# Splitting the gated-FFN SiLU between the Vector and GpSimd engines, with a scaled gate copy from the Scalar engine and rescheduled up, bias and down-projection work

A Trainium2 kernel in raw Bass, reviewed for correctness before it was run.

## The reference

~~~python
import numpy as np
import jax
import jax.numpy as jnp
def _softmax(x, axis=-1):
    return jax.nn.softmax(x, axis=axis)
def _gelu(x):
    return jax.nn.gelu(x, approximate=True)
def _silu(x):
    return jax.nn.silu(x)
def _sigmoid(x):
    return jax.nn.sigmoid(x)
def _layernorm(x, axis=-1, eps=1e-05):
    m = jnp.mean(x, axis=axis, keepdims=True)
    v = jnp.var(x, axis=axis, keepdims=True)
    return (x - m) / jnp.sqrt(v + eps)
def _scatter_add(tgt, idx, src, axis=0):
    return tgt.at[idx].add(src)
def _segment_sum(src, seg, n):
    return jax.ops.segment_sum(src, seg, n)
kernel_name = 'mk_xattn_ffn_d1_seqx_r4_017173'
def setup_inputs(seed: int=0):
    np.random.seed(seed)
    _w = jnp.asarray
    def _rec_inputs():
        import jax
        import jax.numpy as jnp
        _rk = jax.random.key(seed)
        x = 7.22e-05 + 1 * jax.random.normal(jax.random.fold_in(_rk, 1), (16, 256, 256), jnp.float32)
        _lenS = 256 - jax.random.randint(jax.random.fold_in(_rk, 7), (16,), 0, max(1, 256 // 4) + 1, jnp.int32)
        _lenS2 = 256 - jax.random.randint(jax.random.fold_in(_rk, 8), (16,), 0, max(1, 256 // 4) + 1, jnp.int32)
        _ctx_1024P = jax.random.normal(jax.random.fold_in(_rk, 11), (16, 16, 256), jnp.float32)
        _ctx_1024c = jax.random.dirichlet(jax.random.fold_in(_rk, 511), 0.3 * jnp.ones((16,), jnp.float32), (16, 256))
        _ctx_1024t = jnp.einsum('bsk,bkd->bsd', _ctx_1024c, _ctx_1024P)
        _ctx_1024t = _ctx_1024t * jax.lax.rsqrt(jnp.mean(jnp.square(_ctx_1024t)) + 1e-12) * 0.953939
        ctx_1024 = 4.13588e-05 + 0.999923 * (_ctx_1024t + 0.3 * jax.random.normal(jax.random.fold_in(_rk, 611), (16, 256, 256), jnp.float32))
        return (x, ctx_1024)
    x, ctx_1024 = _rec_inputs()
    def _L0_xattn_setup():
        import jax, jax.numpy as jnp
        import numpy as np
        from jax import lax
        NUM_HEADS = 16
        DIM = 256
        BATCH = 4
        SEQ = 512
        key = jax.random.key(seed)
        ks = jax.random.split(key, 12)
        f32 = jnp.float32
        q = jax.random.normal(ks[0], (BATCH, SEQ, DIM), dtype=f32)
        k = jax.random.normal(ks[1], (BATCH, SEQ, DIM), dtype=f32)
        v = jax.random.normal(ks[2], (BATCH, SEQ, DIM), dtype=f32)
        lim = 1.0 / np.sqrt(DIM)
        Wi = jax.random.uniform(ks[3], (DIM, DIM), minval=-lim, maxval=lim, dtype=f32)
        bi = jax.random.uniform(ks[4], (DIM,), minval=-lim, maxval=lim, dtype=f32)
        Wg = jax.random.uniform(ks[5], (DIM, DIM), minval=-lim, maxval=lim, dtype=f32)
        bg = jax.random.uniform(ks[6], (DIM,), minval=-lim, maxval=lim, dtype=f32)
        Wo = jax.random.uniform(ks[7], (DIM, DIM), minval=-lim, maxval=lim, dtype=f32)
        bo = jax.random.uniform(ks[8], (DIM,), minval=-lim, maxval=lim, dtype=f32)
        A = jax.random.normal(ks[9], (DIM, DIM), dtype=f32) * 0.1
        Bm = jax.random.normal(ks[10], (DIM, DIM), dtype=f32) * 0.1
        decay = jnp.full((1, NUM_HEADS, 1), 0.9, dtype=f32)
        return dict(q=q, k=k, v=v, Wi=Wi, bi=bi, Wg=Wg, bg=bg, A=A, Bm=Bm, Wo=Wo, bo=bo, decay=decay)
    _L0_xattn_all = _L0_xattn_setup()
    _L0_xattn_in = {k: v for k, v in _L0_xattn_all.items() if k in ('Wi', 'bi', 'Wg', 'bg', 'A', 'Bm', 'Wo', 'bo', 'decay')}
    del _L0_xattn_all
    def _L0_ffn_setup():
        import jax, jax.numpy as jnp
        import numpy as np
        HIDDEN = 256
        INNER = 1024
        def _weight_quant(w):
            scale = 1.0 / jnp.clip(jnp.mean(jnp.abs(w)), 1e-05)
            wq = jnp.clip(jnp.round(w * scale), -1.0, 1.0) / scale
            return w + jax.lax.stop_gradient(wq - w)
        def _act_quant(x):
            scale = 127.0 / jnp.clip(jnp.max(jnp.abs(x), axis=-1, keepdims=True), 1e-05)
            xq = jnp.clip(jnp.round(x * scale), -128.0, 127.0) / scale
            return x + jax.lax.stop_gradient(xq - x)
        def _bitlinear(x, w):
            return jnp.einsum('bsi,oi->bso', _act_quant(x), _weight_quant(w))
        key = jax.random.key(seed)
        k0, k1, k2, k3 = jax.random.split(key, 4)
        x = jax.random.normal(k0, (4, 512, HIDDEN), dtype=jnp.float32)
        w_gate = jax.random.normal(k1, (INNER, HIDDEN), dtype=jnp.float32) / np.sqrt(HIDDEN)
        w_up = jax.random.normal(k2, (INNER, HIDDEN), dtype=jnp.float32) / np.sqrt(HIDDEN)
        w_down = jax.random.normal(k3, (HIDDEN, INNER), dtype=jnp.float32) / np.sqrt(INNER)
        return {'x': x, 'w_gate': w_gate, 'w_up': w_up, 'w_down': w_down}
    _L0_ffn_all = _L0_ffn_setup()
    _L0_ffn_in = {k: v for k, v in _L0_ffn_all.items() if k in ('w_gate', 'w_up', 'w_down')}
    del _L0_ffn_all
    return {'x': x, 'ctx_1024': ctx_1024, 'L0_xattn_Wi': _L0_xattn_in['Wi'], 'L0_xattn_bi': _L0_xattn_in['bi'], 'L0_xattn_Wg': _L0_xattn_in['Wg'], 'L0_xattn_bg': _L0_xattn_in['bg'], 'L0_xattn_A': _L0_xattn_in['A'], 'L0_xattn_Bm': _L0_xattn_in['Bm'], 'L0_xattn_Wo': _L0_xattn_in['Wo'], 'L0_xattn_bo': _L0_xattn_in['bo'], 'L0_xattn_decay': _L0_xattn_in['decay'], 'L0_ffn_w_gate': _L0_ffn_in['w_gate'], 'L0_ffn_w_up': _L0_ffn_in['w_up'], 'L0_ffn_w_down': _L0_ffn_in['w_down']}
def reference(x, ctx_1024, L0_xattn_Wi, L0_xattn_bi, L0_xattn_Wg, L0_xattn_bg, L0_xattn_A, L0_xattn_Bm, L0_xattn_Wo, L0_xattn_bo, L0_xattn_decay, L0_ffn_w_gate, L0_ffn_w_up, L0_ffn_w_down):
    import jax
    import jax.numpy as jnp
    def _L0_xattn_ref(q, k, v, Wi, bi, Wg, bg, A, Bm, Wo, bo, decay):
        import jax, jax.numpy as jnp
        import numpy as np
        from jax import lax
        NUM_HEADS = 16
        DIM = 256
        BATCH = 4
        SEQ = 512
        B, S, D = q.shape
        H = decay.shape[1]
        hd = D // H
        qh = jnp.moveaxis(q.reshape(B, S, H, hd), 1, 0)
        kh = jnp.moveaxis(k.reshape(B, S, H, hd), 1, 0)
        vh = jnp.moveaxis(v.reshape(B, S, H, hd), 1, 0)
        def step(carry, xs):
            r, state = carry
            qt, kt, vt = xs
            r = decay * r + kt * vt
            retained = (qt * r).reshape(B, D)
            inp = retained @ Wi.T + bi
            gate = jax.nn.sigmoid(inp @ Wg.T + bg)
            blended = gate * state + (1.0 - gate) * inp
            state = jnp.tanh(blended @ A.T + inp @ Bm.T)
            out = state @ Wo.T + bo
            return ((r, state), out)
        r0 = jnp.zeros((B, H, hd), dtype=q.dtype)
        s0 = jnp.zeros((B, D), dtype=q.dtype)
        _, outs = lax.scan(step, (r0, s0), (qh, kh, vh))
        return jnp.moveaxis(outs, 0, 1)
    def _L0_ffn_ref(x, w_gate, w_up, w_down):
        import jax, jax.numpy as jnp
        import numpy as np
        HIDDEN = 256
        INNER = 1024
        def _weight_quant(w):
            scale = 1.0 / jnp.clip(jnp.mean(jnp.abs(w)), 1e-05)
            wq = jnp.clip(jnp.round(w * scale), -1.0, 1.0) / scale
            return w + jax.lax.stop_gradient(wq - w)
        def _act_quant(x):
            scale = 127.0 / jnp.clip(jnp.max(jnp.abs(x), axis=-1, keepdims=True), 1e-05)
            xq = jnp.clip(jnp.round(x * scale), -128.0, 127.0) / scale
            return x + jax.lax.stop_gradient(xq - x)
        def _bitlinear(x, w):
            return jnp.einsum('bsi,oi->bso', _act_quant(x), _weight_quant(w))
        gate = jax.nn.silu(_bitlinear(x, w_gate))
        up = _bitlinear(x, w_up)
        return _bitlinear(gate * up, w_down)
    x = x + _L0_xattn_ref(_layernorm(x, axis=-1), ctx_1024, ctx_1024, L0_xattn_Wi, L0_xattn_bi, L0_xattn_Wg, L0_xattn_bg, L0_xattn_A, L0_xattn_Bm, L0_xattn_Wo, L0_xattn_bo, L0_xattn_decay)
    x = x + _L0_ffn_ref(_layernorm(x, axis=-1), L0_ffn_w_gate, L0_ffn_w_up, L0_ffn_w_down)
    return x
_drawn_inputs = setup_inputs
def setup_inputs(seed=0):
    import zlib
    import numpy as np
    out = dict(_drawn_inputs(seed))
    spreads = {'L0_xattn_decay': (0.8999999761581421, 0.2)}
    factors = {'L0_xattn_bi': 25.561, 'L0_xattn_bg': 38.838}
    for name, (base, spread) in spreads.items():
        noise = np.random.default_rng([zlib.crc32(name.encode()), seed]).standard_normal(out[name].shape)
        drawn = base * np.exp(spread * noise) if base else spread * noise
        out[name] = jnp.asarray(drawn.astype(out[name].dtype))
    for name, factor in factors.items():
        out[name] = (out[name] * factor).astype(out[name].dtype)
    return out
~~~

## The kernel before

This version passed the check below.

Parts that the change does not touch are left out, as marked.

~~~python
from contextlib import ExitStack
import concourse.bass as bass
from concourse import mybir
F32 = mybir.dt.float32
BF16 = mybir.dt.bfloat16
F16 = mybir.dt.float16
ALU = mybir.AluOpType
ACT = mybir.ActivationFunctionType
AX = mybir.AxisListType
P = 128
BATCH, SEQ, DIM, INNER = 16, 256, 256, 1024
STEPS = P // BATCH
TILES = SEQ // STEPS
KB = DIM // P
JB = INNER // P
HALF = INNER // 2
QUARTER = INNER // 4
LAST = STEPS - 1
LN_EPS = 1e-5
CLIP = 1e-5
QMAX = 127.0
KEPT_UNIT = 4096.0
A_PARTS = 3
SILU_PARTS = ((0,), (1,), (2, 3))
MAX_PARTS = ((0,), (1,), (2, 3))
MAGIC = 12582912.0
F16_MAGIC = 1536.0
F16_BITS = 0x6600
MAGIC_16 = MAGIC + F16_BITS
DOWN_BLOCKS = ((), (), (0,1), (2,), (3, 4, 5, 6, 7))
KEPT_ON_VECTOR = 3
UNROLLED = 4
SUM_AT = ((-1, 4), (-1, 6), (0, 0), (0, 2), (0, 5), (0, 6))
TOTAL_AT = ((0, 0), (0, 3), (0, 7))
CAST_AT = ((0, 4), (0, 7), (1, 0), (1, 2), (1, 4), (2, 2))
WEIGHTS_AT = {
    (0, 1): (("mean", 0),), (0, 2): (("inverse", 0), ("round", 0)), (0, 3): (("clamp", 0), ("round", 1)),
    (0, 4): (("clamp", 1), ("mean", 1)), (0, 5): (("inverse", 1),), (0, 6): (("round", 2), ("clamp", 2)),
    (0, 7): (("round", 3),), (1, 0): (("clamp", 3), ("mean", 2)), (1, 1): (("inverse", 2), ("round", 4)),
    (1, 3): (("clamp", 4),), (1, 6): (("round", 5),), (1, 7): (("clamp", 5),),
}
FIRST_PHASE, FIRST_STEADY, FIRST_DRAINING, END_PHASE = -3, 5, TILES - 3, TILES + 3
def gated_recurrence_ffn(nc, x, ctx_t, wi, bi, wg, bg, a, bm, wo, bo, decay, w_gate, w_up, w_down, out):
    with ExitStack() as stack:
        def sb(name, shape, dt=F32):
            return stack.enter_context(nc.sbuf_tensor(name, shape, dt))
        def pair(name, shape, dt=F32):
            return [sb(f"{name}{n}", shape, dt) for n in range(2)]
        def bank(name, dt=F32):
            return stack.enter_context(nc.psum_tensor(name, [P, 2048 // (4 if dt == F32 else 2)], dt))
        def sem(name):
            return stack.enter_context(nc.semaphore(name))
        def sems(name, n):
            return [sem(f"{name}{k}") for k in range(n)]
        wi_sb, wg_sb, a_sb, bm_sb, wo_sb = (sb(n, [P, KB, DIM]) for n in ("wi_sb", "wg_sb", "a_sb", "bm_sb", "wo_sb"))
# ... lines 56 to 70 left out
        decay_mask = sb("decay_mask", [P, KB, BATCH, STEPS + 1])
        x_in = pair("x_in", [P, DIM])
        ctx_in = pair("ctx_in", [P, KB, BATCH, STEPS])
        scan_in = sb("scan_in", [P, KB, BATCH, STEPS + 1])
        r_run = sb("r_run", [P, KB, BATCH, STEPS + 1])
# ... lines 76 to 79 left out
        gate = sb("gate", [P, KB, STEPS, BATCH])
        scaled_gate = pair("scaled_gate", [P, KB, STEPS, BATCH])
        cand = sb("cand", [P, KB, P])
        kept = sb("kept", [P, KB, BATCH])
        kept_hi, kept_lo = sb("kept_hi", [P, KB, BATCH], F16), sb("kept_lo", [P, KB, BATCH], F16)
        state = pair("state", [P, KB, STEPS, BATCH])
        x_res = pair("x_res", [P, DIM])
        x2 = pair("x2", [P, DIM])
        stats_seen = sb("stats_seen", [P, 1])
        stats2, mv2, var2, rstd2 = sb("stats2", [P, 6]), sb("mv2", [P, 2]), sb("var2", [P, 1]), sb("rstd2", [P, 1])
        y = sb("y", [P, DIM])
        y_max, y_step, y_scale = sb("y_max", [P, 1]), sb("y_step", [P, 1]), sb("y_scale", [P, 1])
        y_round = sb("y_round", [P, DIM])
        yq_t = sb("yq_t", [P, KB, P], BF16)
        gu_step = pair("gu_step", [P, 2])
        sig = sb("sig", [P, INNER])
        h = sb("h", [P, INNER])
        h_max = sb("h_max", [P, len(MAX_PARTS)])
        h_top, h_clip, h_inv, h_scale = (sb(n, [P, 1]) for n in ("h_top", "h_clip", "h_inv", "h_scale"))
        d_step = pair("d_step", [P, 1])
        h_round = sb("h_round", [P, INNER])
        hq_t = sb("hq_t", [P, JB, P], BF16)
        x_out = pair("x_out", [P, DIM])
        z_bank = [bank(f"z_bank{n}") for n in range(2)]
        front, down_bank = bank("front"), bank("down_bank")
        g_bank, u_bank = [bank(f"g_bank{n}") for n in range(2)], [bank(f"u_bank{n}") for n in range(2)]
        z = [zb[:, 0:DIM].rearrange("p (k t b) -> p k t b", k=KB, b=BATCH) for zb in z_bank]
        xn_t = front[:, 0:DIM].rearrange("p (k t b) -> p k t b", k=KB, b=BATCH)
        inp_ps = front[:, DIM:2 * DIM].rearrange("p (k n) -> p k n", k=KB)
        gate_ps = front[:, 0:DIM].rearrange("p (k n) -> p k n", k=KB)
        h_t = front[:, :].bitcast(F16).rearrange("p (j n) -> p j n", j=JB)
        wo_ps = [zb[:, DIM:2 * DIM] for zb in z_bank]
        y_t = g_bank[0][:, :].bitcast(F16)[:, 0:DIM].rearrange("p (k n) -> p k n", k=KB)
        down_ps = down_bank[:, 0:DIM]
        def w_half(matrices, m, half):
            return matrices[m][:, half * INNER:(half + 1) * INNER]
        def low_half(rounded):
            return rounded[:, :].bitcast(F16).rearrange("p (n two) -> p n two", two=2)[:, :, 0]
        attn_w = sems("attn_w", 5)
        decay_loaded, small_w = sem("decay_loaded"), sem("small_w")
        ffn_w = sems("ffn_w", 3)
        x_loaded, ctx_loaded, res_loaded, stored = (sems(n, 2) for n in ("x_loaded", "ctx_loaded", "res_loaded", "stored"))
        pool_const, ident_zero, ident_done, mask_zero, mask_done, state_zero = (
            sem(n) for n in ("pool_const", "ident_zero", "ident_done", "mask_zero", "mask_done", "state_zero"))
# ... lines 124 to 127 left out
        stats1_done, mv1_done, var1_done, rstd1_done, xn_done = (
            sem(n) for n in ("stats1_done", "mv1_done", "var1_done", "rstd1_done", "xn_done"))
        xn_t_done, ret_done, wi_done, inp_done, wg_done, gate_done, scaled_gate_done, cand_done, bm_done, ac_done = (
            sem(n) for n in ("xn_t_done", "ret_done", "wi_done", "inp_done", "wg_done", "gate_done", "scaled_gate_done", "cand_done", "bm_done", "ac_done"))
        hi_done, kept_done, lo_done, z_done, state_done = (
            sems(n, STEPS) for n in ("hi_done", "kept_done", "lo_done", "z_done", "state_done"))
        bo_added, wo_done, x2_done, stats2_done, mv2_done, var2_done, rstd2_done = (
            sem(n) for n in ("bo_added", "wo_done", "x2_done", "stats2_done", "mv2_done", "var2_done", "rstd2_done"))
        y_done, y_max_done, y_step_done, y_scale_done, gu_step_done, y_round_done, y_t_done, yq_t_done = (
            sem(n) for n in ("y_done", "y_max_done", "y_step_done", "y_scale_done", "gu_step_done", "y_round_done",
                             "y_t_done", "yq_t_done"))
        g_done, u_done, sig_done = (sems(n, 2) for n in ("g_done", "u_done", "sig_done"))
        silu_done = sems("silu_done", len(SILU_PARTS))
        h_max_done = sems("h_max_done", len(MAX_PARTS))
        up_done = sems("up_done", 4)
        h_top_done, h_clip_done, h_inv_done, h_scale_done, d_step_done, h_round_done = (
            sem(n) for n in ("h_top_done", "h_clip_done", "h_inv_done", "h_scale_done", "d_step_done", "h_round_done"))
        h_t_done, hq_t_done, down_done, x2_copied, out_done = (
            sem(n) for n in ("h_t_done", "hq_t_done", "down_done", "x2_copied", "out_done"))
        def active(tile):
            base, off = tile
            return not isinstance(base, int) or 0 <= base + off < TILES
        def after(eng, semaphore, tile, back_by=0):
            base, off = tile
            count = base + (off + 1 - back_by)
            if isinstance(count, int):
                count = min(count, TILES)
            if not isinstance(count, int) or count > 0:
                eng.wait_ge(semaphore, count)
# ... lines 157 to 177 left out
        def kept_parts(eng, ops, tile, s):
            ops.tensor_tensor(kept[:, :, :], state_before(eng, tile, s), scaled_gate[tile[1] % 2][:, :, s, :],
                              ALU.mult).then_inc(kept_done[s], 1)
            after(eng, kept_done[s], tile)
            after(eng, hi_done[s], tile)
# ... lines 183 to 185 left out
        def _(sp):
# ... lines 187 to 194 left out
            def phase(base, off):
# ... lines 196 to 204 left out
                if isinstance(base, int) and off == FIRST_PHASE + 1:
                    sp.dma_start(bi_sb[:, :], bi).then_inc(small_w, 16)
                    sp.dma_start(bg_sb[:, :], bg).then_inc(small_w, 16)
                    sp.dma_start(bo_sb[:, :], bo.to_broadcast([P, DIM])).then_inc(small_w, 16)
                if active(now):
                    after(sp, x2_done, now, 2)
                    sp.dma_start(x_res[off % 2][:, :], x[base + off, :, :]).then_inc(res_loaded[off % 2], 16)
                if active(stored_tile):
# ... lines 213 to 216 left out
            for b in range(2):
                sp.wait_ge(stored[b], 16 * TILES // 2)
        @block.gpsimd
        def _(pool):
            nc.gpsimd.memset(minus_half[:, :], -0.5)
            nc.gpsimd.memset(eps[:, :], LN_EPS)
            nc.gpsimd.memset(ones[:, :], 1.0).then_inc(pool_const, 1)
            nc.gpsimd.memset(ident[:, :], 0.0).then_inc(ident_zero, 1)
            pool.wait_ge(ident_zero, 1)
            nc.gpsimd.affine_select(out=ident[:, :], in_=ident[:, :], compare_op=ALU.not_equal, fill=1.0, base=0,
                                    pattern=[[-1, P]], channel_multiplier=1).then_inc(ident_zero, 1)
            pool.wait_ge(ident_zero, 2)
            nc.gpsimd.tensor_copy(ident_f16[:, :], ident[:, :]).then_inc(ident_done, 1)
            pool.wait_ge(pool_const, 1)
            def reciprocal_root(rstd, var, mv, mv_ready, var_ready, rstd_ready, norm_read, tile):
                after(pool, mv_ready, tile)
                after(pool, norm_read, tile, 1)
                nc.gpsimd.tensor_tensor(var[:, :], mv[:, 1:2], eps[:, :], ALU.add).then_inc(var_ready, 1)
                after(pool, var_ready, tile)
                nc.gpsimd.tensor_tensor(rstd[:, :], var[:, :], minus_half[:, :], ALU.pow).then_inc(rstd_ready, 1)
            def phase(base, off):
                b = off % 2
                norm_tile, now, back_tile, h_tile = (base, off + 3), (base, off), (base, off - 1), (base, off - 2)
                for s in range(STEPS):
                    if s == KEPT_ON_VECTOR and active(back_tile):
                        reciprocal_root(rstd2, var2, mv2, mv2_done, var2_done, rstd2_done, y_done, back_tile)
                    if active(now) and s != KEPT_ON_VECTOR:
                        if s == 0:
                            after(pool, scaled_gate_done, now)
                        kept_parts(pool, nc.gpsimd, now, s)
                    if s == 4 and active(h_tile):
                        after(pool, x2_done, h_tile)
                        after_dma(pool, stored, h_tile, 2)
                        nc.gpsimd.tensor_tensor(x_out[b][:, :], x2[b][:, :], ones[:, :], ALU.mult).then_inc(x2_copied, 1)
                    if s == 6 and active(norm_tile):
                        reciprocal_root(rstd1, var1, mv1, mv1_done, var1_done, rstd1_done, xn_done, norm_tile)
                    if s == 7 and active(now):
                        after_dma(pool, res_loaded, now)
                        if isinstance(base, int) and off == 0:
                            pool.wait_ge(small_w, 48)
                        nc.gpsimd.tensor_tensor(x_res[b][:, :], x_res[b][:, :], bo_sb[:, :],
                                                ALU.add).then_inc(bo_added, 1)
            phases(pool, phase)
        @block.scalar
        def _(act):
            act.wait_ge(pool_const, 1)
            nc.scalar.activation(abs_junk[:, 0:1], ones[:, 0:1], ACT.Sigmoid)
            for n, (dst, src) in enumerate(((wg_sb, wg), (bm_sb, bm), (a_sb, a), (wo_sb, wo)), start=1):
                act.dma_start(dst[:, :, :].rearrange("p k n -> p (k n)"), src).then_inc(attn_w[n], 16)
            def sum_weights(piece):
                m, half = piece // 2, piece % 2
                act.wait_ge(ffn_w[m], 16)
                if piece:
                    act.wait_ge(w_summed, piece)
                nc.scalar.activation(abs_junk[:, :], w_half(w_f32, m, half), ACT.Abs,
                                     accum_out=w_abs_sum[:, piece:piece + 1]).then_inc(w_summed, 1)
            def cast_weights(piece):
                act.wait_ge(w_clamped, piece + 1)
                nc.scalar.activation(w_half(w_q, piece // 2, piece % 2), w_half(w_f32, piece // 2, piece % 2), ACT.Copy,
                                     bias=-MAGIC).then_inc(w_ready, 1)
            def sigmoid(tile, n, step):
                after(act, g_done[n], tile)
                after(act, gu_step_done, tile)
                after(act, silu_done[n + 1], tile, 1)
                nc.scalar.activation(sig[:, n * HALF:(n + 1) * HALF], g_bank[n][:, :], ACT.Sigmoid,
                                     scale=step[:, 0:1]).then_inc(sig_done[n], 1)
            def phase(base, off):
                b = off % 2
                norm_tile, front_tile, now = (base, off + 3), (base, off + 1), (base, off)
                back_tile, h_tile = (base, off - 1), (base, off - 2)
                static = isinstance(base, int)
                for s in range(STEPS):
                    if active(now):
                        if s == 0:
                            after(act, wo_done, now, 2)
                        after(act, z_done[s], now)
                        nc.scalar.activation(state[b][:, :, s, :], z[b][:, :, s, :],
                                             ACT.Tanh).then_inc(state_done[s], 1)
                    if static and (off, s) in SUM_AT:
# ... lines 296 to 298 left out
                    if s == 0 and active(h_tile):
                        sigmoid(h_tile, 1, gu_step[b])
                    if s == 1 and active(front_tile):
                        if isinstance(base, int) and off == -1:
                            act.wait_ge(small_w, 48)
                        after(act, wi_done, front_tile)
                        after(act, cand_done, front_tile, 1)
                        after(act, bm_done, front_tile, 1)
                        nc.scalar.activation(inp[:, 0, :], inp_ps[:, 0, :], ACT.Identity, bias=bi_sb[:, 0:1])
                        nc.scalar.activation(inp[:, 1, :], inp_ps[:, 1, :], ACT.Identity,
                                             bias=bi_sb[:, 1:2]).then_inc(inp_done, 1)
                    if s == 2 and active(norm_tile):
                        after_dma(act, ctx_loaded, norm_tile)
                        after(act, scanned, norm_tile, 1)
                        nc.scalar.activation(scan_in[:, :, :, 1:STEPS + 1], ctx_in[1 - b][:, :, :, :],
                                             ACT.Square).then_inc(squared, 1)
                    if s == 3 and active(front_tile):
                        after(act, wg_done, front_tile)
                        after(act, cand_done, front_tile, 1)
                        after(act, scaled_gate_done, front_tile, 1)
# ... lines 319 to 322 left out
                    if s == 4 and active(h_tile):
                        after(act, h_scale_done, h_tile)
                        after(act, h_t_done, h_tile, 1)
                        nc.scalar.activation(h_round[:, :], h[:, :], ACT.Copy, bias=MAGIC_16,
                                             scale=h_scale[:, 0:1]).then_inc(h_round_done, 1)
                    if s == 5 and active(back_tile):
                        after(act, y_t_done, back_tile)
                        after(act, u_done[1], back_tile, 1)
                        nc.scalar.activation(yq_t[:, :, :], y_t, ACT.Copy, bias=-F16_MAGIC).then_inc(yq_t_done, 1)
                    if s == 5 and active(front_tile):
                        after(act, gate_done, front_tile)
                        after(act, kept_done[LAST], front_tile, 2)
                        nc.scalar.activation(scaled_gate[1 - b][:, :, :, :], gate[:, :, :, :], ACT.Copy,
                                             scale=KEPT_UNIT).then_inc(scaled_gate_done, 1)
                    if s == 6 and active(back_tile):
                        sigmoid(back_tile, 0, gu_step[1 - b])
                    if s == 7 and active(h_tile):
                        after(act, h_t_done, h_tile)
                        after(act, down_done, h_tile, 1)
                        nc.scalar.activation(hq_t[:, :, :], h_t, ACT.Copy, bias=-F16_MAGIC).then_inc(hq_t_done, 1)
            phases(act, phase)
        @block.vector
        def _(dve):
            def set_up():
# ... lines 347 to 352 left out
                for k in range(KB):
                    nc.vector.tensor_scalar(decay_mask[:, k, :, 1:STEPS + 1],
                                            ones[:, 0:P].rearrange("p (b t) -> p b t", b=BATCH),
                                            decay_sb[:, k:k + 1], None, ALU.mult).then_inc(mask_done, 1)
                dve.wait_ge(mask_done, KB)
                dve.wait_ge(state_zero, 2)
            def split_a():
                dve.wait_ge(attn_w[3], 16)
                nc.vector.tensor_scalar(a_rest[0][:, :, :], a_sb[:, :, :], 1.0 / KEPT_UNIT, None,
                                        ALU.mult).then_inc(a_scaled, 1)
                dve.wait_ge(a_scaled, 1)
                for n in range(A_PARTS):
# ... lines 365 to 370 left out
            def prepare_weights(what, n):
                m, w = n // 2, w_half(w_f32, n // 2, n % 2) if what in ("round", "clamp") else None
                if what == "mean":
# ... lines 374 to 376 left out
                    dve.wait_ge(w_joined, n + 1)
                    nc.vector.tensor_scalar(w_mean[:, n:n + 1], w_total[:, n:n + 1], 1.0 / (DIM * INNER), CLIP, ALU.mult,
                                            ALU.max).then_inc(w_meaned, 1)
                if what == "inverse":
                    dve.wait_ge(w_meaned, n + 1)
                    nc.vector.reciprocal(w_scale[:, n:n + 1], w_mean[:, n:n + 1]).then_inc(w_scaled, 1)
                if what == "round":
                    dve.wait_ge(w_scaled, m + 1)
                    nc.vector.tensor_scalar(w, w, w_scale[:, m:m + 1], MAGIC, ALU.mult, ALU.add).then_inc(w_rounded, 1)
                if what == "clamp":
                    dve.wait_ge(w_rounded, n + 1)
                    nc.vector.tensor_scalar(w, w, MAGIC - 1.0, MAGIC + 1.0, ALU.max, ALU.min).then_inc(w_clamped, 1)
            def recur(tile, s):
                if s == 0:
                    after(dve, scaled_gate_done, tile)
                nc.vector.tensor_tensor(kept_hi[:, :, :], state_before(dve, tile, s),
                                        scaled_gate[tile[1] % 2][:, :, s, :], ALU.mult).then_inc(hi_done[s], 1)
                if s == KEPT_ON_VECTOR:
                    kept_parts(dve, nc.vector, tile, s)
            def silu_part(tile, n, step):
                at, to = SILU_PARTS[n][0] * QUARTER, (SILU_PARTS[n][-1] + 1) * QUARTER
                half = at // HALF
                after(dve, sig_done[half], tile)
                if n == 0:
                    after(dve, h_round_done, tile, 1)
                nc.vector.scalar_tensor_tensor(h[:, at:to], g_bank[half][:, at - half * HALF:to - half * HALF],
                                               step[:, 0:1], sig[:, at:to], ALU.mult, ALU.mult).then_inc(silu_done[n], 1)
            def up_quarter(tile, q):
                n, at = q // 2, q % 2 * QUARTER
                after(dve, u_done[n], tile)
                after(dve, silu_done[min(q, len(SILU_PARTS) - 1)], tile)
                part = h[:, q * QUARTER:(q + 1) * QUARTER]
                nc.vector.tensor_tensor(part, part, u_bank[n][:, at:at + QUARTER], ALU.mult).then_inc(up_done[q], 1)
            def max_part(tile, n):
                for q in MAX_PARTS[n]:
                    after(dve, up_done[q], tile)
                after(dve, h_top_done, tile, 1)
                at, to = MAX_PARTS[n][0] * QUARTER, (MAX_PARTS[n][-1] + 1) * QUARTER
                nc.vector.tensor_reduce(h_max[:, n:n + 1], h[:, at:to], AX.X, ALU.max,
                                        apply_absolute_value=True).then_inc(h_max_done[n], 1)
            def phase(base, off):
                b = off % 2
                now, front_tile, next_tile, norm_tile = (base, off), (base, off + 1), (base, off + 2), (base, off + 3)
                back_tile, h_tile, last_tile = (base, off - 1), (base, off - 2), (base, off - 3)
                for s in range(STEPS):
                    if active(now):
                        recur(now, s)
                    if isinstance(base, int):
                        for what, n in WEIGHTS_AT.get((off, s), ()):
                            prepare_weights(what, n)
                    if s == 0 and active(h_tile):
                        up_quarter(h_tile, 0)
                        silu_part(h_tile, 1, gu_step[b])
                        max_part(h_tile, 0)
                        up_quarter(h_tile, 1)
                    if s == 1 and active(h_tile):
                        max_part(h_tile, 1)
                        silu_part(h_tile, 2, gu_step[b])
                    if s == 2:
                        if active(h_tile):
                            up_quarter(h_tile, 2)
                        if active(back_tile):
                            after(dve, wo_done, back_tile)
                            after(dve, bo_added, back_tile)
                            after(dve, x2_copied, back_tile, 2)
                            nc.vector.tensor_tensor(x2[1 - b][:, :], wo_ps[1 - b], x_res[1 - b][:, :],
                                                    ALU.add).then_inc(x2_done, 1)
                        if active(h_tile):
                            up_quarter(h_tile, 3)
                        if active(back_tile):
                            after(dve, x2_done, back_tile)
                            nc.vector.bn_stats(stats2[:, :], x2[1 - b][:, :]).then_inc(stats2_done, 1)
                        if active(back_tile):
                            after(dve, stats2_done, back_tile)
                            nc.vector.tensor_copy(stats_seen[:, :], stats2[:, 0:1])
                            nc.vector.bn_aggr(mv2[:, :], stats2[:, :]).then_inc(mv2_done, 1)
                    if s == 3:
                        if active(h_tile):
                            max_part(h_tile, 2)
                        if active(back_tile):
                            after(dve, rstd2_done, back_tile)
                            nc.vector.tensor_scalar(y[:, :], x2[1 - b][:, :], mv2[:, 0:1], rstd2[:, :], ALU.subtract,
                                                    ALU.mult).then_inc(y_done, 1)
                    if s == 4:
                        if active(h_tile):
                            for n in range(len(MAX_PARTS)):
                                after(dve, h_max_done[n], h_tile)
                            nc.vector.tensor_reduce(h_top[:, :], h_max[:, :], AX.X, ALU.max).then_inc(h_top_done, 1)
# ... lines 465 to 468 left out
                        if active(h_tile):
                            after(dve, h_top_done, h_tile)
                            nc.vector.tensor_scalar(h_clip[:, :], h_top[:, :], gu_step[b][:, 1:2], CLIP, ALU.mult, ALU.max).then_inc(h_clip_done, 1)
                        if active(back_tile):
                            after(dve, y_max_done, back_tile)
                            nc.vector.tensor_scalar(y_step[:, :], y_max[:, :], CLIP, 1.0 / QMAX, ALU.max,
                                                    ALU.mult).then_inc(y_step_done, 1)
                        if active(h_tile):
                            after(dve, h_clip_done, h_tile)
# ... lines 478 to 481 left out
                        if active(h_tile):
                            after(dve, h_inv_done, h_tile)
                            after(dve, h_round_done, h_tile, 1)
                            nc.vector.tensor_scalar(h_scale[:, :], h_inv[:, :], QMAX, gu_step[b][:, 1:2], ALU.mult,
                                                    ALU.mult).then_inc(h_scale_done, 1)
                        if active(back_tile):
                            after(dve, y_scale_done, back_tile)
# ... lines 489 to 511 left out
                    if s == 5 and active(next_tile):
# ... lines 513 to 515 left out
                        nc.vector.tensor_tensor(ret[:, :, :, :], xn_t,
                                                r_run[:, :, :, 1:STEPS + 1].rearrange("p k b t -> p k t b"),
                                                ALU.mult).then_inc(ret_done, 1)
                    if s == 6 and active(back_tile):
                        nc.vector.tensor_scalar(gu_step[1 - b][:, :], w_mean[:, 0:2], y_step[:, :], None,
                                                ALU.mult).then_inc(gu_step_done, 1)
                    if s == 6 and active(h_tile):
                        nc.vector.tensor_scalar(d_step[b][:, :], h_clip[:, :], 1.0 / QMAX, w_mean[:, 2:3], ALU.mult,
                                                ALU.mult).then_inc(d_step_done, 1)
                    if s == 6 and active(norm_tile):
                        after(dve, squared, norm_tile)
                        after(dve, carried, norm_tile)
                        after(dve, ret_done, norm_tile, 1)
                        nc.vector.tensor_tensor_scan(
                            r_run[:, :, :, :].rearrange("p k b t -> p (k b t)"),
                            decay_mask[:, :, :, :].rearrange("p k b t -> p (k b t)"),
                            scan_in[:, :, :, :].rearrange("p k b t -> p (k b t)"), 0.0, ALU.mult,
                            ALU.add).then_inc(scanned, 1)
                    if s == 6 and active(last_tile):
                        after(dve, down_done, last_tile)
                        after(dve, d_step_done, last_tile)
                        after(dve, x2_copied, last_tile)
                        nc.vector.scalar_tensor_tensor(x_out[1 - b][:, :], down_ps, d_step[1 - b][:, :],
                                                       x_out[1 - b][:, :], ALU.mult, ALU.add).then_inc(out_done, 1)
                    if s == 7 and active(norm_tile):
                        after(dve, rstd1_done, norm_tile)
                        after(dve, xn_t_done, norm_tile, 1)
                        nc.vector.tensor_scalar(xn[:, :], x_in[1 - b][:, :], mv1[:, 0:1], rstd1[:, :], ALU.subtract,
                                                ALU.mult).then_inc(xn_done, 1)
                    if s == 7 and active(back_tile):
                        silu_part(back_tile, 0, gu_step[1 - b])
                if isinstance(base, int) and off == -2:
                    split_a()
            phases(dve, phase)
        @block.tensor
        def _(pe):
            def product(out_ps, weights, moving, done):
                for n in range(KB):
                    for k in range(KB):
                        last = nc.tensor.matmul(out_ps[:, n, :], weights[:, k, n * P:(n + 1) * P], moving[:, k, :],
                                                start=(k == 0), stop=(k == KB - 1))
                last.then_inc(done, 1)
            def into_z(b, n, weights, moving, start=False):
# ... lines 559 to 569 left out
            def inner_block(weights, ps, n, k):
                return nc.tensor.matmul(ps[:, :], yq_t[:, k, :], weights[:, k, n * HALF:(n + 1) * HALF],
                                        start=(k == 0), stop=(k == KB - 1))
            def inner_product(tile, weights, ps, n, done):
# ... lines 574 to 585 left out
            def phase(base, off):
# ... lines 587 to 590 left out
                for s in range(STEPS):
                    if active(now):
# ... lines 593 to 596 left out
                        after(pe, lo_done[s], now)
                        step_products(now, s, kept_lo, A_PARTS - 1).then_inc(z_done[s], 1)
                    if s == 0 and active(front_tile):
                        if static and off == -1:
# ... lines 601 to 630 left out
                    if s == 3 and active(front_tile):
# ... lines 632 to 636 left out
                        last.then_inc(bm_done, 1)
                    if s < len(DOWN_BLOCKS) and active(last_tile):
                        if static and off == 3 and s == 0:
                            pe.wait_ge(w_ready, 6)
                        down_part(last_tile, DOWN_BLOCKS[s])
                    if s == 4 and active(next_tile):
                        after(pe, xn_done, next_tile)
                        after(pe, gate_done, front_tile)
                        for k in range(KB):
                            last = nc.tensor.transpose(front[:, k * P:(k + 1) * P], xn[:, k * P:(k + 1) * P],
                                                       ident[:, :])
                        last.then_inc(xn_t_done, 1)
                    if s == 5 and active(back_tile):
                        after(pe, y_round_done, back_tile)
                        after(pe, silu_done[1], back_tile, 1)
                        for k in range(KB):
                            last = nc.tensor.transpose(y_t[:, k, :], low_half(y_round)[:, k * P:(k + 1) * P],
                                                       ident_f16[:, :])
                        last.then_inc(y_t_done, 1)
                    if s == 5 and active(front_tile):
                        if static and off == -1:
                            pe.wait_ge(attn_w[3], 16)
                        after(pe, cand_done, front_tile)
                        into_z(1 - b, 0, a_sb, cand)
                        into_z(1 - b, 1, a_sb, cand).then_inc(ac_done, 1)
                    if s == 6 and active(back_tile):
                        if static and off == 1:
                            pe.wait_ge(w_ready, 4)
                        after(pe, yq_t_done, back_tile)
                        inner_product(back_tile, wgate_q, g_bank[0], 0, g_done[0])
                    if s == 6 and active(h_tile):
                        after(pe, h_round_done, h_tile)
                        after(pe, ret_done, next_tile)
                        after(pe, gate_done, front_tile)
                        for j in range(JB):
                            last = nc.tensor.transpose(h_t[:, j, :], low_half(h_round)[:, j * P:(j + 1) * P],
                                                       ident_f16[:, :])
                        last.then_inc(h_t_done, 1)
                    if s == 7 and active(back_tile):
                        after(pe, up_done[1], back_tile, 1)
                        inner_product(back_tile, wup_q, u_bank[0], 0, u_done[0])
                        after(pe, silu_done[2], back_tile, 1)
                        inner_product(back_tile, wgate_q, g_bank[1], 1, g_done[1])
            pe.wait_ge(ident_done, 1)
            phases(pe, phase)
_INS = ["x", "ctx_t", "wi", "bi", "wg", "bg", "a", "bm", "wo", "bo", "decay", "w_gate", "w_up", "w_down"]
def kernel(x, ctx_1024, L0_xattn_Wi, L0_xattn_bi, L0_xattn_Wg, L0_xattn_bg, L0_xattn_A, L0_xattn_Bm, L0_xattn_Wo,
           L0_xattn_bo, L0_xattn_decay, L0_ffn_w_gate, L0_ffn_w_up, L0_ffn_w_down):
    import numpy as np
    import concourse.bacc as bacc
    from concourse import mybir as _mybir
    from concourse.bass_utils import run_bass_kernel_spmd
    def by_feature(v):
        return np.ascontiguousarray(np.asarray(v).reshape(KB, P).T)
    def transposed(w):
# ... lines 692 to 707 left out
    args = [nc.dram_tensor(n, arrays[n].shape, _mybir.dt.from_np(arrays[n].dtype), kind="ExternalInput").ap()
            for n in _INS]
    args.append(nc.dram_tensor("out", (TILES, P, DIM), _mybir.dt.float32, kind="ExternalOutput").ap())
# ... lines 711 to 714 left out
~~~

## The change

The change takes half of the SiLU product off the Vector engine. For each half of the gate projection, the Scalar engine computes the sigmoid. It then writes `g * step` for the upper quarter into a new SBUF buffer, `scaled_g`, so that GpSimd, which cannot read PSUM, can form that quarter of `h`. The Vector engine keeps the lower quarter straight from PSUM and does all the up multiplications. The `bo` addition and the down-projection blocks move to other steps to balance the load.

~~~diff
--- before.py
+++ after.py
@@ -20,15 +20,14 @@
 CLIP = 1e-5
 QMAX = 127.0
 KEPT_UNIT = 4096.0
 A_PARTS = 3
-SILU_PARTS = ((0,), (1,), (2, 3))
 MAX_PARTS = ((0,), (1,), (2, 3))
 MAGIC = 12582912.0
 F16_MAGIC = 1536.0
 F16_BITS = 0x6600
 MAGIC_16 = MAGIC + F16_BITS
-DOWN_BLOCKS = ((), (), (0,1), (2,), (3, 4, 5, 6, 7))
+DOWN_BLOCKS = ((), (0,), (1,), (), (2, 3, 4, 5, 6, 7))
 KEPT_ON_VECTOR = 3
 UNROLLED = 4
 SUM_AT = ((-1, 4), (-1, 6), (0, 0), (0, 2), (0, 5), (0, 6))
 TOTAL_AT = ((0, 0), (0, 3), (0, 7))
@@ -92,8 +91,9 @@
         y_round = sb("y_round", [P, DIM])
         yq_t = sb("yq_t", [P, KB, P], BF16)
         gu_step = pair("gu_step", [P, 2])
         sig = sb("sig", [P, INNER])
+        scaled_g = pair("scaled_g", [P, QUARTER])
         h = sb("h", [P, INNER])
         h_max = sb("h_max", [P, len(MAX_PARTS)])
         h_top, h_clip, h_inv, h_scale = (sb(n, [P, 1]) for n in ("h_top", "h_clip", "h_inv", "h_scale"))
         d_step = pair("d_step", [P, 1])
@@ -136,9 +136,9 @@
         y_done, y_max_done, y_step_done, y_scale_done, gu_step_done, y_round_done, y_t_done, yq_t_done = (
             sem(n) for n in ("y_done", "y_max_done", "y_step_done", "y_scale_done", "gu_step_done", "y_round_done",
                              "y_t_done", "yq_t_done"))
         g_done, u_done, sig_done = (sems(n, 2) for n in ("g_done", "u_done", "sig_done"))
-        silu_done = sems("silu_done", len(SILU_PARTS))
+        scaled_g_done, silu_done = sems("scaled_g_done", 2), sems("silu_done", 4)
         h_max_done = sems("h_max_done", len(MAX_PARTS))
         up_done = sems("up_done", 4)
         h_top_done, h_clip_done, h_inv_done, h_scale_done, d_step_done, h_round_done = (
             sem(n) for n in ("h_top_done", "h_clip_done", "h_inv_done", "h_scale_done", "d_step_done", "h_round_done"))
@@ -233,8 +233,16 @@
                 after(pool, norm_read, tile, 1)
                 nc.gpsimd.tensor_tensor(var[:, :], mv[:, 1:2], eps[:, :], ALU.add).then_inc(var_ready, 1)
                 after(pool, var_ready, tile)
                 nc.gpsimd.tensor_tensor(rstd[:, :], var[:, :], minus_half[:, :], ALU.pow).then_inc(rstd_ready, 1)
+            def silu_quarter(tile, n):
+                at = n * HALF + QUARTER
+                after(pool, scaled_g_done[n], tile)
+                after(pool, sig_done[n], tile)
+                if n == 0:
+                    after(pool, h_round_done, tile, 1)
+                nc.gpsimd.tensor_tensor(h[:, at:at + QUARTER], scaled_g[n][:, :], sig[:, at:at + QUARTER],
+                                        ALU.mult).then_inc(silu_done[2 * n + 1], 1)
             def phase(base, off):
                 b = off % 2
                 norm_tile, now, back_tile, h_tile = (base, off + 3), (base, off), (base, off - 1), (base, off - 2)
                 for s in range(STEPS):
@@ -249,9 +257,13 @@
                         after_dma(pool, stored, h_tile, 2)
                         nc.gpsimd.tensor_tensor(x_out[b][:, :], x2[b][:, :], ones[:, :], ALU.mult).then_inc(x2_copied, 1)
                     if s == 6 and active(norm_tile):
                         reciprocal_root(rstd1, var1, mv1, mv1_done, var1_done, rstd1_done, xn_done, norm_tile)
-                    if s == 7 and active(now):
+                    if s == 1 and active(h_tile):
+                        silu_quarter(h_tile, 1)
+                    if s == 7 and active(back_tile):
+                        silu_quarter(back_tile, 0)
+                    if s == 5 and active(now):
                         after_dma(pool, res_loaded, now)
                         if isinstance(base, int) and off == 0:
                             pool.wait_ge(small_w, 48)
                         nc.gpsimd.tensor_tensor(x_res[b][:, :], x_res[b][:, :], bo_sb[:, :],
@@ -276,11 +288,14 @@
                                      bias=-MAGIC).then_inc(w_ready, 1)
             def sigmoid(tile, n, step):
                 after(act, g_done[n], tile)
                 after(act, gu_step_done, tile)
-                after(act, silu_done[n + 1], tile, 1)
+                after(act, silu_done[2 * n], tile, 1)
+                after(act, silu_done[2 * n + 1], tile, 1)
                 nc.scalar.activation(sig[:, n * HALF:(n + 1) * HALF], g_bank[n][:, :], ACT.Sigmoid,
                                      scale=step[:, 0:1]).then_inc(sig_done[n], 1)
+                nc.scalar.activation(scaled_g[n][:, :], g_bank[n][:, QUARTER:HALF], ACT.Copy,
+                                     scale=step[:, 0:1]).then_inc(scaled_g_done[n], 1)
             def phase(base, off):
                 b = off % 2
                 norm_tile, front_tile, now = (base, off + 3), (base, off + 1), (base, off)
                 back_tile, h_tile = (base, off - 1), (base, off - 2)
@@ -392,20 +407,19 @@
                 nc.vector.tensor_tensor(kept_hi[:, :, :], state_before(dve, tile, s),
                                         scaled_gate[tile[1] % 2][:, :, s, :], ALU.mult).then_inc(hi_done[s], 1)
                 if s == KEPT_ON_VECTOR:
                     kept_parts(dve, nc.vector, tile, s)
-            def silu_part(tile, n, step):
-                at, to = SILU_PARTS[n][0] * QUARTER, (SILU_PARTS[n][-1] + 1) * QUARTER
-                half = at // HALF
-                after(dve, sig_done[half], tile)
+            def silu_quarter(tile, n, step):
+                at = n * HALF
+                after(dve, sig_done[n], tile)
                 if n == 0:
                     after(dve, h_round_done, tile, 1)
-                nc.vector.scalar_tensor_tensor(h[:, at:to], g_bank[half][:, at - half * HALF:to - half * HALF],
-                                               step[:, 0:1], sig[:, at:to], ALU.mult, ALU.mult).then_inc(silu_done[n], 1)
+                nc.vector.scalar_tensor_tensor(h[:, at:at + QUARTER], g_bank[n][:, 0:QUARTER], step[:, 0:1],
+                                               sig[:, at:at + QUARTER], ALU.mult, ALU.mult).then_inc(silu_done[2 * n], 1)
             def up_quarter(tile, q):
                 n, at = q // 2, q % 2 * QUARTER
                 after(dve, u_done[n], tile)
-                after(dve, silu_done[min(q, len(SILU_PARTS) - 1)], tile)
+                after(dve, silu_done[q], tile)
                 part = h[:, q * QUARTER:(q + 1) * QUARTER]
                 nc.vector.tensor_tensor(part, part, u_bank[n][:, at:at + QUARTER], ALU.mult).then_inc(up_done[q], 1)
             def max_part(tile, n):
                 for q in MAX_PARTS[n]:
@@ -425,25 +439,23 @@
                         for what, n in WEIGHTS_AT.get((off, s), ()):
                             prepare_weights(what, n)
                     if s == 0 and active(h_tile):
                         up_quarter(h_tile, 0)
-                        silu_part(h_tile, 1, gu_step[b])
+                        up_quarter(h_tile, 1)
                         max_part(h_tile, 0)
-                        up_quarter(h_tile, 1)
                     if s == 1 and active(h_tile):
                         max_part(h_tile, 1)
-                        silu_part(h_tile, 2, gu_step[b])
+                        silu_quarter(h_tile, 1, gu_step[b])
+                        up_quarter(h_tile, 2)
                     if s == 2:
                         if active(h_tile):
-                            up_quarter(h_tile, 2)
+                            up_quarter(h_tile, 3)
                         if active(back_tile):
                             after(dve, wo_done, back_tile)
                             after(dve, bo_added, back_tile)
                             after(dve, x2_copied, back_tile, 2)
                             nc.vector.tensor_tensor(x2[1 - b][:, :], wo_ps[1 - b], x_res[1 - b][:, :],
                                                     ALU.add).then_inc(x2_done, 1)
-                        if active(h_tile):
-                            up_quarter(h_tile, 3)
                         if active(back_tile):
                             after(dve, x2_done, back_tile)
                             nc.vector.bn_stats(stats2[:, :], x2[1 - b][:, :]).then_inc(stats2_done, 1)
                         if active(back_tile):
@@ -542,9 +554,9 @@
                         after(dve, xn_t_done, norm_tile, 1)
                         nc.vector.tensor_scalar(xn[:, :], x_in[1 - b][:, :], mv1[:, 0:1], rstd1[:, :], ALU.subtract,
                                                 ALU.mult).then_inc(xn_done, 1)
                     if s == 7 and active(back_tile):
-                        silu_part(back_tile, 0, gu_step[1 - b])
+                        silu_quarter(back_tile, 0, gu_step[1 - b])
                 if isinstance(base, int) and off == -2:
                     split_a()
             phases(dve, phase)
         @block.tensor
@@ -647,9 +659,10 @@
                                                        ident[:, :])
                         last.then_inc(xn_t_done, 1)
                     if s == 5 and active(back_tile):
                         after(pe, y_round_done, back_tile)
-                        after(pe, silu_done[1], back_tile, 1)
+                        after(pe, silu_done[0], back_tile, 1)
+                        after(pe, scaled_g_done[0], back_tile, 1)
                         for k in range(KB):
                             last = nc.tensor.transpose(y_t[:, k, :], low_half(y_round)[:, k * P:(k + 1) * P],
                                                        ident_f16[:, :])
                         last.then_inc(y_t_done, 1)
@@ -675,8 +688,9 @@
                     if s == 7 and active(back_tile):
                         after(pe, up_done[1], back_tile, 1)
                         inner_product(back_tile, wup_q, u_bank[0], 0, u_done[0])
                         after(pe, silu_done[2], back_tile, 1)
+                        after(pe, scaled_g_done[1], back_tile, 1)
                         inner_product(back_tile, wgate_q, g_bank[1], 1, g_done[1])
             pe.wait_ge(ident_done, 1)
             phases(pe, phase)
 _INS = ["x", "ctx_t", "wi", "bi", "wg", "bg", "a", "bm", "wo", "bo", "decay", "w_gate", "w_up", "w_down"]
~~~

## The check

The check is the build for the chip, then a run in the instruction-level simulator with its race detector on. The run must end, and the outputs must be finite and agree with the reference within bounds. The ways it can end:

A. it passes
B. a data race: two accesses to the same memory (SBUF, PSUM or DRAM) that nothing orders, a PSUM bank conflict among them
C. a semaphore race: a wait that different increments can meet, or an increment or clear that is not ordered with a wait and can change what the wait sees
D. deadlock or hang: instructions wait on each other for ever, whether the build finds the cycle, the simulator stops, or the run times out
E. NaN or inf turns up in an output or on the way
F. wrong values: finite, but they differ from the reference by more than the check allows
G. a read of memory that was never written or still holds another tile's data, or an access out of bounds
H. the build refuses the kernel: no space, an operand or instruction that the hardware rules do not allow, or a check of the builder such as low-precision accumulation
I. the chip stops the program with an error

## The review, before the run

In phase p, `now` is tile p, `back_tile` is p-1 and `h_tile` is p-2.

**`g_bank[n]`, the riskiest place.** The PE writes it, and ACT and DVE read it.
- PE against the readers is ordered. The `y_t` transposes wait for `silu_done[0]` and `scaled_g_done[0]` of the previous tile. The gate product into bank 1 waits for `silu_done[2]` and `scaled_g_done[1]`. The sigmoid's read is covered because `silu_done[2 * n]` follows `sig_done[n]`.
- ACT against DVE is not ordered. ACT issues the sigmoid with `.then_inc(sig_done[n], 1)` and then a second PSUM read, `nc.scalar.activation(scaled_g[n][:, :], g_bank[n][:, QUARTER:HALF], ACT.Copy, ...)`.
- DVE's `silu_quarter` waits on ACT for that tile through `after(dve, sig_done[n], tile)` alone, then reads `g_bank[n][:, 0:QUARTER]`. The increment that releases DVE is the one just before ACT's Copy.
- Both reads cover all 128 partitions of one 2 KiB bank: columns 0–255 on DVE, 256–511 on ACT. No chain of waits joins them in either direction. DVE waits on something after the Copy only once its own PSUM read has been issued, at the latest at `up_quarter(tile, 2n+1)`, through `silu_done[2n+1]`.
- The Trainium skill's PSUM page says that two engines on one bank and quadrant collide even at disjoint columns, reads against reads included. The old code had one ACT reader, and every DVE read followed it through `sig_done`, so this overlap is new. It recurs for both halves of every tile. A wait by DVE on `scaled_g_done[n]` would close it.

**`sig` and `scaled_g`.** ACT rewrites them only after `silu_done[2 * n]` and `silu_done[2 * n + 1]` of the previous tile. That covers the DVE and GpSimd readers. GpSimd waits for both `scaled_g_done[n]` and `sig_done[n]`. Safe.

**`h`.** GpSimd's quarter 1 waits for `h_round_done` of the previous tile. Quarter 3 follows it in GpSimd program order. `up_quarter` waits for `silu_done[q]` for all four q, so DVE's in-place update follows GpSimd's write. Safe.

**`gu_step`.** The extra ACT read is ordered before the next write of that buffer, through `scaled_g_done`, `silu_done[1]` or `[3]`, and DVE's `up_quarter`. Safe.

**Semaphores.** `silu_done[0]` and `[2]` come from DVE, `[1]` and `[3]` from GpSimd, and `scaled_g_done` from ACT. Each rises once per tile, and for tile 0 the `back_by=1` waits vanish. Three semaphores are added, which stays within the limit.

**Deadlock.**
- GpSimd does `kept_parts` for step 1 before quarter 3, and for step 7 before quarter 1, so the recurrence feeds the PE first.
- DVE's `up_quarter(h_tile, 1)` at s=0 needs GpSimd work from s=7 of phase p-1. `up_quarter(h_tile, 3)` at s=2 follows `recur(now, 2)`, and GpSimd's quarter 3 needs only ACT's s=0.
- `up_quarter(h_tile, 2)` now sits at s=1 and needs `u_done[1]`, whose PE product is in the omitted lines. It is safe if issued at s=0 or 1. If it were after step 2's products, DVE could never reach `recur(now, 2)`. The s=0 or s=1 position is likelier.

**Bias move.** `bo_added` at s=5 still follows `res_loaded`, and its consumer is at s=2 of the next phase. Safe.

**Down blocks.** 0 through 7 each appear once and in order. Block 0 at s=1 needs `hq_t` from the previous phase's s=7. Empty tuples were already used.

**Space, operands, numerics.** `scaled_g` adds 2 KiB per partition. GpSimd touches only SBUF. The product `(g * step) * sig` keeps its fp32 order, so values should agree.

Least trust: the unordered ACT Copy and DVE SiLU reads of one `g_bank[n]`. The remaining doubt is whether the detector counts two reads as a bank conflict.

A 0.33, B 0.54, C 0.02, D 0.06, E 0.005, F 0.02, G 0.01, H 0.01, I 0.005.

Forecast: B.

## The result

The version failed with a data race.

~~~text
PsumBankConflict: PSUM bank conflict (core 0): DVE READ(g_bank0) and the earlier Activation READ(g_bank0) both use PSUM bank 4, partitions 0-31, and nothing orders them: the earlier instruction is Activation instruction #54 and engine DVE is only synchronized with Activation instructions through #53. Two engines may not access one 2048-byte PSUM bank within the same 32-partition quadrant at the same time, reads included and whether or not their bytes overlap (here partitions 0-127 on Activation and 0-127 on DVE): the bank is one single-ported RAM per partition and the hardware does not arbitrate. On trn2 the NEFF runs to completion and NRT reports TRAINIUM_NC_ERROR_TYPE_PSUM_COLLISION (NRT_EXEC_COMPLETED_WITH_ERR, code 1004), a colliding read can return corrupted data and a colliding Activation or DVE write is mostly dropped; measured for every pairing of a PE write, an Activation read or write and a DVE read or write in one block, clean across quadrants and across banks. Order the two with a semaphore wait, or put them on different banks. (neuron-cc's scheduler fences such pairs, in a pass concourse does not run; Tile serializes the accesses to each PSUM bank.)
Prior Instruction I-1072 : ACT Activation out=[dt.float32@scaled_g0_set:[[256, 128], [1, 256]]] in=[dt.float32@g_bank0_set+256:[[512, 128], [1, 256]], 0, dt.float32@gu_step0_set:[[2, 128], [1, 1]], 0] func=ActivationFunctionType.Copy  update:S[scaled_g_done0]++1
Current Instruction I-1874 : DVE TensorScalarPtr wait:S[sig_done0]>=1 out=[dt.float32@h_set:[[1024, 128], [1, 256]]] in=[dt.float32@g_bank0_set:[[512, 128], [1, 256]], dt.float32@gu_step0_set:[[2, 128], [1, 1]], dt.float32@sig_set:[[1024, 128], [1, 256]]] op0=AluOpType.mult reverse0=False op1=AluOpType.mult reverse1=False apply_transpose=False is_tensor_scalar_addr=False is_scalar_tensor_tensor=True is_tensor_tensor_scan=False negate_second_output=False  update:S[silu_done0]++1
~~~

## The repair

A later version passed the same check. Against the failing version:

~~~diff
--- before.py
+++ after.py
@@ -404,18 +404,19 @@
             def recur(tile, s):
                 if s == 0:
                     after(dve, scaled_gate_done, tile)
                 nc.vector.tensor_tensor(kept_hi[:, :, :], state_before(dve, tile, s),
                                         scaled_gate[tile[1] % 2][:, :, s, :], ALU.mult).then_inc(hi_done[s], 1)
                 if s == KEPT_ON_VECTOR:
                     kept_parts(dve, nc.vector, tile, s)
             def silu_quarter(tile, n, step):
                 at = n * HALF
+                after(dve, scaled_g_done[n], tile)
                 after(dve, sig_done[n], tile)
                 if n == 0:
                     after(dve, h_round_done, tile, 1)
                 nc.vector.scalar_tensor_tensor(h[:, at:at + QUARTER], g_bank[n][:, 0:QUARTER], step[:, 0:1],
                                                sig[:, at:at + QUARTER], ALU.mult, ALU.mult).then_inc(silu_done[2 * n], 1)
             def up_quarter(tile, q):
                 n, at = q // 2, q % 2 * QUARTER
                 after(dve, u_done[n], tile)
                 after(dve, silu_done[q], tile)
~~~

## Why

**The fault.** The new Scalar-engine code makes two reads of one PSUM bank in a row:

- the sigmoid over `g_bank[n][:, :]`, ending `.then_inc(sig_done[n], 1)`;
- the Copy over `g_bank[n][:, QUARTER:HALF]`, ending `.then_inc(scaled_g_done[n], 1)`.

The Vector engine's `silu_quarter` reads `g_bank[n][:, 0:QUARTER]`. Its only wait on the Scalar engine for that tile is `after(dve, sig_done[n], tile)`. The instruction that releases it is therefore the sigmoid, one before the Copy. Nothing holds the Vector read until the Copy has ended, and nothing holds the Copy until the Vector read has ended.

**The tool's message, counted.** The Vector instruction carries `wait:S[sig_done0]>=1`. `after` waits for `base + (off + 1 - back_by)`, so a count of 1 means tile 0. For that tile the `h_round_done` wait comes to 0 and is not emitted, so `silu_quarter` adds no other wait there.

Tile 0 is `back_tile` in the phase where `now` is tile 1. The Scalar engine calls `sigmoid` there at `s == 6`, and the Vector engine calls `silu_quarter` at `s == 7`.

The message says the Copy is `Activation instruction #54` and that DVE is synchronized `through #53`. It does not print #53. The sigmoid comes directly before the Copy in code order and makes the increment on `sig_done[0]`, so #53 is almost certainly the sigmoid.

The columns are disjoint: 256–511 for the Copy, 0–255 for the Vector read. That does not help, because the bank holds 512 fp32 columns and both instructions cover partitions 0–127. The rule is kept per bank and quadrant, reads included.

**Why it is new.** In the old `sigmoid` the Scalar engine read the gate product once per half, and every Vector read of it waited for `sig_done`. The change added a second read after that signal and left the Vector wait where it was.

**The repair.** It is one line, `after(dve, scaled_g_done[n], tile)`, ahead of the Vector read. The Copy raises that semaphore when it completes, so the Vector read now starts after both Scalar reads. This is a cure, not a silencing: the two accesses are really put in order.

The opposite order was already there. The next tile's sigmoid waits for `silu_done[2 * n]` of the previous tile, which the Vector read increments.

The line cannot close a cycle. The Copy follows the sigmoid on the same engine with no wait between them, so whatever lets the sigmoid run lets the Copy run.

The repair contains nothing else. Indexing by `n` covers `g_bank[1]` as well. The code shows the same gap there, but the message printed is for `g_bank0`, and no report on the other half was seen.

**What else the passing run settles.** The moved `bo` addition, the new `DOWN_BLOCKS`, the earlier `up_quarter` calls and the GpSimd quarters all stay in the passing version. They are therefore not a second fault under this check. How much time the added wait costs is not shown.

## On a chip

Yes, it could do harm: the Trainium skill's PSUM page reports measured collisions for a ScalarE read against a VectorE read in one bank and quadrant, even at disjoint columns, with status 1004 and mostly wrong data for the readers. Here nothing orders the two reads once the sigmoid has ended, so they can overlap; how often they would is not shown, and this kernel was not run on a chip.

## The review in hindsight

The forecast was right and named the exact pair. The deciding step was to ask which Scalar instruction makes the increment that frees the Vector engine: "The increment that releases DVE is the one just before ACT's Copy." Using the bank, not the columns, as the unit of conflict finished the argument.

Two flaws remain. "The old code had one ACT reader" is not true of bank 0. `y_t` is a view of `g_bank[0]`, and the Scalar engine reads it to make `yq_t`. That read is ordered: it follows `y_t_done`, and the gate product waits for `yq_t_done`. The review's list of accesses left it out all the same.

The review also kept 0.33 for a pass, on the doubt whether the detector counts two reads as a bank conflict. The skill page it had just cited says that two reads do collide on the chip, and ending B names PSUM bank conflicts.

## What to carry to other kernels

When an engine gains a second access to a PSUM bank, check whether the semaphore other engines wait on is still raised by its last access to that bank; a signal from the first access covers nothing after it. Count conflicts per bank and 32-partition quadrant between engines, with reads against reads included and disjoint columns no excuse. When one tile's work is split between two engines that both read PSUM, check every pair of their accesses that shares a bank and quadrant: each needs an order, or one of the two must move to another bank or quadrant.
